# A change to a kernel

A Trainium2 kernel in Tile for eight cores. Each change is traced through the code before it is run; then its result is given, and at the end why.

## The inputs

From the reference program:

~~~python
kernel_name = 'mk_adj_resnorm_d2_adj_r2_eb3365'
~~~

The reference program's inputs, by name, type and shape, before any split over the cores:

~~~text
x: bfloat16 [3072, 128]
adj: bfloat16 [3072, 3072]
L0_gnn_w_h: bfloat16 [384, 128]
L0_gnn_w_hf: bfloat16 [256, 128]
L0_gnn_wq: bfloat16 [2, 128, 128]
L0_gnn_wk: bfloat16 [2, 128, 128]
L0_gnn_wv: bfloat16 [2, 128, 128]
L0_gnn_ffn_w: bfloat16 [2, 128, 128]
L0_gnn_ffn_b: bfloat16 [2, 128]
L1_gnn_W0: bfloat16 [3, 128, 128]
L1_gnn_b0: bfloat16 [128]
L1_gnn_W1: bfloat16 [3, 128, 128]
L1_gnn_b1: bfloat16 [128]
~~~

## The kernel

This version passes the check below.

~~~python
import concourse.bass as bass
from concourse import mybir
from concourse.masks import make_identity
BF = mybir.dt.bfloat16
F32 = mybir.dt.float32
ACT = mybir.ActivationFunctionType
ALU = mybir.AluOpType
R, T, P = 8, 3, 128
GROUPS = [list(range(8))]
ORDER = [(0, 0), (0, 1), (1, 0), (1, 1), (0, 2), (1, 2), (2, 0), (2, 1), (2, 2)]
ORDERED = {mybir.EngineType.PE, mybir.EngineType.Activation, mybir.EngineType.DVE, mybir.EngineType.Pool}
def input_shard_spec():
    return {"adj": (("core_a", "core_b", "hbm"), None)}
def kernel(tc, ins, outs):
    nc = tc.nc
    out = outs[0]
    with (
        tc.sbuf_pool(name="const", bufs=1) as cp,
        tc.sbuf_pool(name="work", bufs=2) as wp,
        tc.psum_pool(name="psum", bufs=2) as pp,
        tc.tile_pool(name="dram", bufs=1, space=bass.MemoryType.DRAM) as dp,
    ):
        Body(tc, nc, ins, out, cp, wp, pp, dp).run()
class Body:
    def __init__(self, tc, nc, ins, out, cp, wp, pp, dp):
        self.tc, self.nc, self.ins, self.out = tc, nc, ins, out
        self.cp, self.wp, self.pp, self.dp = cp, wp, pp, dp
    def c(self, shape, dt, name):
        return self.cp.tile(shape, dt, name=name, tag=name)
    def w(self, shape, dt, name, bufs=2):
        return self.wp.tile(shape, dt, name=name, tag=name, bufs=bufs)
    def bank(self, k, shape, dt, name):
        self.nps = getattr(self, "nps", 0) + 1
        return self.pp.tile(shape, dt, name=f"{name}_{self.nps}", tag=f"ps{self.nps}", bufs=1, offset=2048 * k)
    def big(self, shape, dt, name):
        self.kb = (getattr(self, "kb", -1) + 1) % len(self.slots)
        return self.bank(2 * self.slots[self.kb], shape, dt, name)
    def rot(self, shape, dt, name):
        self.kr = (getattr(self, "kr", -1) + 1) % len(self.rots)
        return self.bank(self.rots[self.kr], shape, dt, name)
    def att_ps(self, shape, dt, name):
        return self.bank(6, shape, dt, name)
    def misc(self, shape, dt, name="misc"):
        self.kmm = (getattr(self, "kmm", -1) + 1) % len(self.miscs)
        return self.bank(self.miscs[self.kmm], shape, dt, name)
    def m1(self, shape, dt, name):
        if self.late:
            self.km = 13 - getattr(self, "km", 6)
            return self.bank(self.km, shape, dt, name)
        return self.misc(shape, dt, name)
    def warm(self, n, rhs, lhs=None):
        ps = self.att_ps([P, 512], F32, "warm")
        for _ in range(n):
            self.nc.tensor.matmul(ps[:, :rhs.shape[-1]], rhs[:, :P] if lhs is None else lhs, rhs, start=True, stop=True)
    def load(self):
        nc, ins = self.nc, self.ins
        self.A = [self.c([P, 3072], BF, f"A{c}") for c in range(T)]
        adj = ins["adj"][:, :].rearrange("(p t) j -> p t j", t=T)
        self.xall = self.c([P, R, T, P], BF, "xall")
        x = ins["x"][:, :].rearrange("(r p t) f -> p r (t f)", r=R, t=T)
        xv = self.xall[:].rearrange("p r t f -> p r (t f)")
        sy, ac = nc.sync, nc.scalar
        for h, q in enumerate((sy, ac)):
            q.dma_start(out=xv[:, h * 4:(h + 1) * 4], in_=x[:, h * 4:(h + 1) * 4])
        self.wh = self.c([P, 3, P], BF, "wh")
        ac.dma_start(out=self.wh[:], in_=ins["L0_gnn_w_h"][:, :].rearrange("(i p) f -> p i f", p=P))
        self.whf = self.c([P, 2, P], BF, "whf")
        ac.dma_start(out=self.whf[:], in_=ins["L0_gnn_w_hf"][:, :].rearrange("(i p) f -> p i f", p=P))
        for h in range(2):
            sy.dma_start(out=self.A[0][:, h * 1536:(h + 1) * 1536], in_=adj[:, 0, h * 1536:(h + 1) * 1536])
        self.nat = {}
        sy.dma_start(out=self.A[1][:], in_=adj[:, 1, :])
        for n in ("wk", "wv", "wq", "ffn_w"):
            self.nat[n] = self.c([P, 2, P], BF, "nat_" + n)
            if n == "ffn_w":
                sy.dma_start(out=self.A[2][:], in_=adj[:, 2, :])
            sy.dma_start(out=self.nat[n][:], in_=ins["L0_gnn_" + n][:, :, :].rearrange("b o f -> o b f"))
        self.fb = self.c([1, 2, P], BF, "fb")
        sy.dma_start(out=self.fb[:], in_=ins["L0_gnn_ffn_b"][:, :].rearrange("(o b) f -> o b f", o=1))
        self.W = {}
        for l in range(2):
            self.W[l] = self.c([P, 3, P], BF, f"W{l}")
            sy.dma_start(out=self.W[l][:], in_=ins[f"L1_gnn_W{l}"][:, :, :].rearrange("k f o -> f k o"))
        self.bb = self.c([1, P], BF, "bb")
        sy.dma_start(out=self.bb[:], in_=ins["L1_gnn_b0"][:].rearrange("(o f) -> o f", o=1))
        sy.dma_start(out=self.b1[0:1, :], in_=ins["L1_gnn_b1"][:].rearrange("(o f) -> o f", o=1))
    def consts(self):
        nc = self.nc
        self.idb = self.c([P, P], BF, "idb")
        self.idf = self.c([P, P], F32, "idf")
        make_identity(nc, self.idb[:])
        make_identity(nc, self.idf[:])
        self.wz = self.c([P, P], BF, "wz")
        nc.vector.memset(self.wz[:], 0.5)
        self.mhalf = self.c([P, 1], F32, "mhalf")
        nc.vector.memset(self.mhalf[:], -0.5)
        self.mone = self.c([P, 1], F32, "mone")
        nc.vector.memset(self.mone[:], -1.0)
        self.xe = self.c([P, P + 1], F32, "xe")
        nc.vector.memset(self.xe[:, P:], (1e-6 * P) ** 0.5)
        self.ones = self.c([2, P], BF, "ones")
        nc.vector.memset(self.ones[:], 1.0)
        iot = self.c([P, 24], mybir.dt.int32, "iot")
        nc.gpsimd.iota(iot[:], pattern=[[1, 24]], base=0, channel_multiplier=0)
        self.iota = self.c([P, 24], F32, "iota")
        nc.gpsimd.tensor_copy(self.iota[:], iot[:])
        self.st = [self.c([P, 9], F32, f"st{i}") for i in range(2 * T)]
        for st in self.st:
            nc.gpsimd.memset(st[:, 6:8], 0.0)
            nc.gpsimd.memset(st[:, 8:9], 1e-5 * P)
        warm = self.c([P, 1], F32, "warmt")
        nc.scalar.activation(warm[:], self.mhalf[:], ACT.Tanh)
        self.warm(26, self.wz[:])
        pid = nc.scalar.partition_id()
        self.xl = self.c([P, T * P], BF, "xl")
        nc.scalar.copy(
            self.xl[:], self.xall[:].rearrange("p r t f -> p r (t f)")[:, bass.ds(pid, 1), :].rearrange("p o f -> p (o f)")
        )
    def setup(self):
        nc = self.nc
        V, S, PE = nc.vector, nc.scalar, nc.tensor
        G = self.att_ps([P, 512], F32, "G")
        for i in range(24):
            s = self.xall[:, i // 3, i % 3, :]
            PE.matmul(G[:, :P], s, s, start=(i == 0), stop=(i == 23))
        Gf = self.c([P, P], F32, "Gf")
        V.tensor_copy(Gf[:], G[:, :P])
        ps = self.rot([P, 3, P], BF, "xlps")
        for c in range(T):
            PE.transpose(ps[:, c, :], self.xl[:, c * P:(c + 1) * P], self.idb[:])
        xlT = self.c([P, 3, P], BF, "xlT")
        xlTf = self.c([P, 3, P], F32, "xlTf")
        S.copy(xlTf[:], ps[:])
        self.adj_quarter(0, 0)
        self.adj_quarter(0, 1)
        gx = self.rot([P, T * P], F32, "Gx")
        for c in range(T):
            PE.matmul(gx[:, c * P:(c + 1) * P], xlTf[:, c, :], Gf[:], start=True, stop=True)
        cn2 = self.c([P, T], F32, "cn2")
        rcn = self.c([P, T], F32, "rcn")
        for c in range(T):
            junk = self.w([P, P], F32, "junk")
            V.tensor_tensor_reduce(junk[:], gx[:, c * P:(c + 1) * P], self.xl[:, c * P:(c + 1) * P], 1.0, 0.0, ALU.mult, ALU.add, cn2[:, c:c + 1])
        nc.gpsimd.tensor_tensor(rcn[:], cn2[:], self.mhalf[:].to_broadcast([P, T]), ALU.pow)
        S.copy(xlT[:], ps[:])
        self.adj_quarter(0, 2)
        self.adj_quarter(0, 3)
        wps = self.rot([P, 4, P], BF, "wtps")
        for i, src in enumerate((self.whf[:, 0, :], self.whf[:, 1, :], self.wh[:, 1, :], self.wh[:, 2, :])):
            PE.transpose(wps[:, i, :], src, self.idb[:])
        wt = self.c([P, 4, P], BF, "wt")
        V.tensor_copy(wt[:], wps[:])
        self.xlT, self.wt = xlT, wt
        self.gxs = self.c([P, T, P], F32, "gxs")
        for c in range(T):
            S.mul(self.gxs[:, c, :], gx[:, c * P:(c + 1) * P], rcn[:, c:c + 1])
    def attw(self, b):
        nc, V = self.nc, self.nc.vector
        ps = self.rot([P, 3, P], BF, f"wt_{b}")
        for i, n in enumerate(("wk", "wv", "wq")):
            nc.tensor.transpose(ps[:, i, :], self.nat[n][:, b, :], self.idb[:])
        wqd = self.c([P, 2, 2, 64], BF, f"wqd{b}")
        wkd = self.c([P, 2, 2, 64], BF, f"wkd{b}")
        wv = self.c([P, P], BF, f"wv{b}")
        hd = [ps[:, i, :].rearrange("p (h d) -> p h d", h=2) for i in (0, 2)]
        for d in range(2):
            V.tensor_copy(wkd[:, :, d, :], hd[0])
        V.tensor_copy(wv[:], ps[:, 1, :])
        for d in range(2):
            V.tensor_copy(wqd[:, :, d, :], hd[1])
        self.wqd.append(wqd)
        self.wkd.append(wkd)
        self.wv.append(wv)
    def ffw(self):
        ps = self.rot([P, 2, P], BF, "ffps")
        for b in range(2):
            self.nc.tensor.transpose(ps[:, b, :], self.nat["ffn_w"][:, b, :], self.idb[:])
        ff = self.c([P, 2, P], F32, "ff")
        self.nc.vector.tensor_copy(ff[:], ps[:])
        self.ffT = [ff[:, b, :] for b in range(2)]
        yield
        ps = self.rot([P, 2], F32, "bbps")
        self.nc.tensor.matmul(ps[:, 0:1], self.bb[:], self.ones[0:1, 0:1], start=True, stop=True)
        self.nc.tensor.matmul(ps[:, 1:2], self.fb[:, 0, :], self.ones[0:1, 0:1], start=True, stop=True)
        self.b0T = self.c([P, 1], F32, "b0T")
        self.nc.vector.tensor_copy(self.b0T[:], ps[:, 0:1])
        self.nfb = self.c([P, 1], F32, "nfb")
        self.nc.vector.tensor_scalar(self.nfb[:], ps[:, 1:2], -1.0, None, ALU.mult)
        yield
        ps = self.rot([P, P], F32, "fbps")
        self.nc.tensor.matmul(ps[:], self.ones[0:1, :], self.fb[:, 1, :], start=True, stop=True)
        self.fbb = self.c([P, P], F32, "fbb")
        self.nfbb = self.c([P, P], F32, "nfbb")
        self.nc.vector.tensor_copy(self.fbb[:], ps[:])
        self.nc.vector.tensor_scalar(self.nfbb[:], ps[:], -1.0, None, ALU.mult)
        yield
        ctr = self.c([P, P], BF, "ctr")
        self.nc.gpsimd.tensor_scalar(ctr[:], self.idb[:], -1.0 / P, None, ALU.add)
        ps = self.rot([P, P], F32, "W2cps")
        self.nc.tensor.matmul(ps[:], ctr[:], self.W2x[0][:], start=True, stop=True)
        self.W2c = self.c([P, P], BF, "W2c")
        self.nc.vector.tensor_copy(self.W2c[:], ps[:])
        yield
    def adj_quarter(self, c, u):
        nc = self.nc
        A = self.A[c][:].rearrange("q (r p t) -> q r t p", r=R, t=T)
        if u == 0:
            self.adjT.append(self.c([P, R, T, P], BF, f"adjT{c}"))
        ps = self.rot([P, 2 * T, P], BF, "adjps")
        for i in range(2):
            for t in range(T):
                nc.tensor.transpose(ps[:, i * T + t, :], A[:, u * 2 + i, t, :], self.idb[:])
        dst = self.adjT[c][:, u * 2:u * 2 + 2, :, :].rearrange("p r t n -> p (r t) n")
        (nc.vector.tensor_copy if u % 2 and (c, u) != (2, 3) else nc.scalar.copy)(dst, ps[:])
    def y_part(self, c, hook=None):
        nc, PE = self.nc, self.nc.tensor
        Y = self.rot([P, P], F32, "Yps")
        for i in range(24):
            if i == 12 and hook:
                hook()
            if c == 0 and i == 12:
                Wps = self.rot([P, 2 * P], F32, "Wps")
                PE.matmul(Wps[:], self.wh[:, 0, :], self.wt[:, 0:2, :].rearrange("p a b -> p (a b)"), start=True, stop=True)
                self.Wf = self.c([P, 2 * P], F32, "Wf")
                nc.vector.tensor_copy(self.Wf[:], Wps[:])
            PE.matmul(Y[:], self.xall[:, i // T, i % T, :], self.adjT[c][:, i // T, i % T, :], start=(i == 0), stop=False)
        PE.matmul(Y[:], self.gxs[:, c, :], self.idf[:], start=False, stop=True)
        Yf = self.w([P, P], F32, "Yf")
        nc.vector.tensor_copy(Yf[:], Y[:])
        self.Yf[c] = Yf
    def f_part(self, c):
        nc, PE, V = self.nc, self.nc.tensor, self.nc.vector
        f0 = self.rot([P, P], F32, "f0")[:]
        PE.matmul(f0, self.wt[:, 2, :], self.xlT[:, c, :], start=True, stop=False)
        PE.matmul(f0, self.Wf[:, :P], self.Yf[c][:], start=False, stop=True)
        r0 = self.w([P, P], F32, "r0")
        V.tensor_scalar(r0[:], f0, 0.0, None, ALU.max)
        f12 = self.rot([P, 2, P], F32, "f12")
        f1, f2 = f12[:, 0, :], f12[:, 1, :]
        PE.matmul(f2, self.wt[:, 3, :], self.xlT[:, c, :], start=True, stop=True)
        PE.matmul(f1, self.Wf[:, P:], self.Yf[c][:], start=True, stop=True)
        t1 = self.w([P, P], F32, "t1")
        V.tensor_tensor(t1[:], r0[:], f1, ALU.mult)
        xh = self.w([P, P], BF, "xTh", bufs=3)
        V.tensor_tensor(xh[:], t1[:], f2, ALU.add)
        xT = self.c([P, P], F32, f"x0_{c}")
        V.tensor_tensor(xT[:], t1[:], f2, ALU.add)
        self.xT[c], self.xh[c] = xT, xh
    def send(self, dst, src, sem, pat):
        self.nsend += 1
        self.cc.remote_dma_broadcast_einops(dst, src, remote_sem=sem, repeat=pat, local_sem=self.s_loc)
        self.sent.append(src)
    def prepare(self, b, c):
        nc, V = self.nc, self.nc.vector
        xh = self.xh[c]
        kk = self.misc([P, 3 * P], F32, "kk")
        for h in range(2):
            nc.tensor.matmul(kk[:, h * P:(h + 1) * P], self.wkd[b][:, h, :, :].rearrange("p a d -> p (a d)"), xh[:], start=True, stop=True)
        nc.tensor.matmul(kk[:, 2 * P:], xh[:], self.wv[b][:], start=True, stop=True)
        kv = self.c([P, 3 * P], BF, f"kv{b}{c}")
        V.tensor_copy(kv[:], kk[:])
        self.send(self.KV[b][c][:], kv[:, :2 * P], self.s_kv[b][c], "R p f -> S p R f")
        self.cc.wait_inc(self.s_kv[b][c], 16, acquire=[self.KV[b][c][:]])
        self.send(self.VV[b][c][:], kv[:, 2 * P:], self.s_vv[b][c], "R p f -> S p R f")
        self.cc.wait_inc(self.s_vv[b][c], 16, acquire=[self.VV[b][c][:]])
        xlo = self.w([P, P], BF, "xTl")
        V.tensor_tensor(xlo[:], self.xT[c][:], xh[:], ALU.subtract)
        yield
        qps = self.misc([P, 2 * P], F32, "qps")
        for h in range(2):
            w = self.wqd[b][:, h, :, :].rearrange("p a d -> p (a d)")
            nc.tensor.matmul(qps[:, h * P:(h + 1) * P], w, xh[:], start=True, stop=False)
            nc.tensor.matmul(qps[:, h * P:(h + 1) * P], w, xlo[:], start=False, stop=True)
        QQ = self.c([P, 2 * P], BF, f"QQ{b}{c}")
        V.tensor_copy(QQ[:], qps[:])
        V.tensor_tensor(QQ[64:, :], qps[64:, :], QQ[64:, :], ALU.subtract)
        self.QQ[b, c] = QQ
        yield
    def epilogue(self, b, c, att):
        nc, V = self.nc, self.nc.vector
        last = (b, c) == (1, T - 1)
        cp = nc.scalar.copy if last else V.tensor_copy
        af = self.w([P, P], F32, "af")
        cp(af[:], att)
        if b == 0:
            xpb = self.w([P, P], F32, "xpb")
            V.tensor_scalar(xpb[:], self.xT[c][:], self.nfb[:], None, ALU.subtract)
        yield 2 if b else 3
        if last:
            self.km = 6
        ps = self.m1([P, P], F32, "aT")[:]
        nc.tensor.transpose(ps, af[:], self.idf[:])
        if last:
            z = self.m1([P, P], F32, "z")
            nc.tensor.matmul(z[:], self.ones[0:1, :], self.fb[:, b, :], start=True, stop=False)
        aT = self.w([P, P], F32, "aTs")
        cp(aT[:], ps)
        yield 1 if b else 2
        if not last:
            z = self.m1([P, P], F32, "z")
        if b == 0:
            nc.tensor.matmul(z[:], self.ffT[b], aT[:], start=True, stop=True)
            xh = self.w([P, P], BF, "xTh", bufs=3)
            V.scalar_tensor_tensor(xh[:], z[:], self.nfb[:], xpb[:], ALU.max, ALU.add)
            xT = self.c([P, P], F32, f"x1_{c}")
            V.scalar_tensor_tensor(xT[:], z[:], self.nfb[:], xpb[:], ALU.max, ALU.add)
            self.xT[c], self.xh[c] = xT, xh
            yield 2
            for _ in self.prepare(1, c):
                yield 2
            xp = self.m1([P, P], F32, "xn1ps")
            nc.tensor.transpose(xp[:], xT[:], self.idf[:])
            xn = self.c([P, P], F32, f"xn1_{c}")
            if c < T - 1:
                V.tensor_tensor(xn[:], xp[:], self.fbb[:], ALU.add)
            else:
                V.tensor_copy(xn[:], xp[:])
            self.xN[c] = xn
            return
        x = self.xe[:, :P] if last else self.c([P, P], F32, f"x2_{c}")
        zm = self.w([P, P], F32, "zm")
        junk = self.w([P, P], F32, "junk")
        fl2 = self.w([P, 1], F32, "fl2")
        rfl = self.w([P, 1], F32, "rfl")
        xb = self.c([P, P], BF, f"xb{c}")
        xn = self.w([P, P], F32, "xn")
        xs = self.c([P, 2 * P], BF, f"xns{c}")
        if last:
            nc.tensor.matmul(z[:], aT[:], self.ffT[b], start=False, stop=True)
            nc.scalar.activation(zm[:], z[:], ACT.Relu)
            nc.gpsimd.tensor_tensor(x[:], zm[:], self.xN[c][:], ALU.add)
            nc.scalar.activation(self.w([P, P + 1], F32, "junke")[:], self.xe[:], ACT.Square, accum_out=fl2[:])
            nc.gpsimd.tensor_tensor(rfl[:], fl2[:], self.mhalf[:], ALU.pow)
            yield 1
            nc.scalar.mul(xn[:], x[:], rfl[:])
        else:
            nc.tensor.matmul(z[:], aT[:], self.ffT[b], start=True, stop=True)
            V.tensor_tensor(zm[:], z[:], self.nfbb[:], ALU.max)
            V.tensor_tensor(x[:], zm[:], self.xN[c][:], ALU.add)
            V.tensor_tensor_reduce(junk[:], x[:], x[:], 1.0, 1e-6 * P, ALU.mult, ALU.add, fl2[:])
            nc.gpsimd.tensor_tensor(rfl[:], fl2[:], self.mhalf[:], ALU.pow)
            yield 3
            V.tensor_scalar(xn[:], x[:], rfl[:], None, ALU.mult)
        nc.gpsimd.tensor_copy(xb[:], x[:])
        yield 1 + c
        ps = self.m1([P, P], F32, "xnT")
        nc.tensor.transpose(ps[:], xn[:], self.idf[:])
        cp(xs[:, :P], ps[:])
        hi, lo = (x[:] for x in self.XN[c])
        self.send(hi, xs[:, :P], self.s_xn[c][0], "R p f -> S p R f")
        if c:
            self.cc.wait_inc(self.s_xn[c][0], 16, acquire=[hi])
        if last:
            yield 1
        V.tensor_tensor(xs[:, P:], ps[:], xs[:, :P], ALU.subtract)
        self.xns[c] = xs
        self.send(lo, xs[:, P:], self.s_xn[c][1], "R p f -> S p R f")
        if c:
            self.cc.wait_inc(self.s_xn[c][1], 16, acquire=[lo])
        else:
            self.cc.wait_inc(self.s_xn[c][1], 32, acquire=[hi, lo])
        self.send(self.XD[c * R * P:(c + 1) * R * P, :].rearrange("(r p) f -> r p f", r=R), xb[:], self.s_xd, "R p f -> S R p f")
        if last:
            self.cc.wait_inc(self.s_xd, 48, acquire=[self.XD[:, :]])
    def advance(self, g):
        d = next(g, None)
        if d is None:
            self.side.remove(g)
        else:
            self.due[g] = self.half + d
    def halfstep(self):
        self.half += 1
        for g in list(self.side):
            if self.due[g] <= self.half:
                self.advance(g)
    def score(self, un):
        nc = self.nc
        b, c, t, u = un
        sc = self.big([P, 4, 2, P], F32, "sc")
        for i in range(4):
            for h in range(2):
                nc.tensor.matmul(sc[:, i, h, :], self.KV[b][t][:, u * 4 + i, h * P:(h + 1) * P], self.QQ[b, c][:, h * P:(h + 1) * P], start=True, stop=True)
        S = self.w([P, 4, 2, P], BF, "S", bufs=4)
        nc.scalar.activation(S[:], sc[:], ACT.Tanh)
        return S
    def av(self, un, S):
        nc = self.nc
        b, c, t, u = un
        if (b, c) not in self.att:
            self.att[b, c] = self.bank(5 + (b + c) % 2, [P, P], F32, "att")
            self.seen[b, c] = 0
        att = self.att[b, c]
        for i in range(4):
            for h in range(2):
                k = self.seen[b, c]
                self.seen[b, c] += 1
                nc.tensor.matmul(
                    att[:, h * 64:(h + 1) * 64], S[:, i, h, :],
                    self.VV[b][t][:, u * 4 + i, h * 64:(h + 1) * 64],
                    start=(k == 0), stop=(k == 47), skip_group_check=True,
                )
        if self.seen[b, c] == 48:
            g = self.epilogue(b, c, att[:])
            self.side.append(g)
            self.advance(g)
    def unit(self):
        un = self.units.pop(0)
        self.pend.append((un, self.score(un)))
        self.halfstep()
        if len(self.pend) > 2:
            self.av(*self.pend.pop(0))
        self.halfstep()
    def fill(self, n, data, k=3):
        ps = self.bank(k, [P, 512], F32, "fill")
        for _ in range(n):
            self.nc.tensor.matmul(ps[:], self.idb[:], data[:, :512], start=True, stop=True)
    def attention(self):
        while len(self.units) > 1:
            self.unit()
        un = self.units.pop(0)
        self.pend.append((un, self.score(un)))
    def cos(self):
        nc, V = self.nc, self.nc.vector
        self.slots = [0, 1, 2]
        self.cand = [self.c([P, T, 8], F32, f"cand{c}") for c in range(T)]
        self.ci = [self.c([P, T, 8], mybir.dt.uint32, f"ci{c}") for c in range(T)]
        self.Zt = [self.c([P, T], F32, f"Zt{c}") for c in range(T)]
        self.kb = 1
        exs = [self.c([P, 1024], BF, f"ex{i}") for i in range(2)]
        def mm(i, ps, *parts):
            c, t = ORDER[i]
            lh, ll = self.xns[c][:, :P], self.xns[c][:, P:]
            hi, lo = self.XN[t]
            for part, u in parts:
                w = slice(u * 4, (u + 1) * 4)
                if part == "hi":
                    nc.tensor.matmul(ps[:, u, :], lh, hi[:, w, :], start=True, stop=False)
                    nc.tensor.matmul(ps[:, u, :], ll, hi[:, w, :], start=False, stop=False)
                else:
                    nc.tensor.matmul(ps[:, u, :], lh, lo[:, w, :], start=False, stop=True)
        def vmax(i, ps):
            c, t = ORDER[i]
            V.max(self.cand[c][:, t, :], ps[:].rearrange("p a b -> p (a b)"))
        def soft(i, ps):
            c, t = ORDER[i]
            nm = self.w([P, 1], F32, "nm")
            nc.scalar.mul(nm[:], self.cand[c][:, t, 0:1], -1.0)
            nc.scalar.activation(exs[i % 2][:], ps[:].rearrange("p a b -> p (a b)"), ACT.Exp, bias=nm[:], scale=1.0, accum_out=self.Zt[c][:, t:t + 1])
        def index(i, ps):
            c, t = ORDER[i]
            V.max_index(self.ci[c][:, t, :], self.cand[c][:, t, :], ps[:].rearrange("p a b -> p (a b)"))
        n = len(ORDER)
        ps = [None] * n
        def scan(i):
            ps[i] = self.big([P, 2, 512], F32, "cosps")
            mm(i, ps[i], ("hi", 0), ("hi", 1), ("lo", 0), ("lo", 1))
        def to(g, mark):
            while next(g) != mark:
                pass
        def zipped(gs, mark):
            gs = list(gs)
            while gs:
                for g in list(gs):
                    if next(g) == mark:
                        gs.remove(g)
        top = {c: self.top3(c) for c in range(T)}
        self.halfstep()
        while self.side:
            self.halfstep()
        scan(0)
        while self.pend:
            self.av(*self.pend.pop(0))
        (tail,) = self.side
        self.late = True
        vmax(0, ps[0])
        ps[1] = self.big([P, 2, 512], F32, "cosps")
        mm(1, ps[1], ("hi", 0))
        self.advance(tail)
        mm(1, ps[1], ("hi", 1), ("lo", 0), ("lo", 1))
        index(0, ps[0])
        self.advance(tail)
        soft(0, ps[0])
        self.advance(tail)
        scan(2)
        vmax(1, ps[1])
        index(1, ps[1])
        self.advance(tail)
        soft(1, ps[1])
        vmax(2, ps[2])
        index(2, ps[2])
        soft(2, ps[2])
        scan(3)
        self.advance(tail)
        vmax(3, ps[3])
        index(3, ps[3])
        soft(3, ps[3])
        g0, g1, g2 = (self.top3(c) for c in range(T))
        scan(4)
        vmax(4, ps[4])
        to(g0, "max")
        index(4, ps[4])
        to(g0, "rank")
        soft(4, ps[4])
        scan(5)
        vmax(5, ps[5])
        to(g0, "pos")
        for _ in range(2):
            next(g0)
        to(g1, "max")
        to(g0, "A")
        index(5, ps[5])
        to(g1, "rank")
        soft(5, ps[5])
        next(g0)
        to(g1, "pos")
        next(g0)
        next(g1)
        next(g1)
        to(g0, "B")
        to(g1, "A")
        scan(6)
        vmax(6, ps[6])
        next(g1)
        next(g0)
        next(g1)
        next(g0)
        to(g1, "B")
        to(g0, "C")
        scan(7)
        vmax(7, ps[7])
        soft(7, ps[7])
        scan(8)
        vmax(8, ps[8])
        next(g1)
        next(g0)
        to(g1, "C")
        index(6, ps[6])
        to(g2, "max")
        to(g0, "S")
        index(7, ps[7])
        soft(6, ps[6])
        to(g0, "D")
        to(g0, "E")
        to(g2, "rank")
        to(g2, "pos")
        index(8, ps[8])
        to(g2, "A")
        next(g1)
        to(g1, "S")
        to(g0, "F")
        soft(8, ps[8])
        self.mid = lambda mark: to(g1, mark)
        self.rest = lambda mark: to(g2, mark)
        self.both = lambda mark: zipped((g0, g1), mark)
    def top3(self, c):
        nc, V = self.nc, self.nc.vector
        cand, Zt = self.cand[c], self.Zt[c]
        cf = cand[:].rearrange("p t e -> p (t e)")
        v8 = self.w([P, 8], F32, "v8")
        V.max(v8[:], cf)
        yield "max"
        nv = self.w([P, 1], F32, "nv")
        nc.scalar.mul(nv[:], v8[:, 0:1], -1.0)
        wt = self.w([P, T], F32, "wtz")
        nc.scalar.activation(wt[:], cand[:, :, 0], ACT.Exp, bias=nv[:], scale=1.0)
        e3 = self.w([P, 3], F32, "e3")
        nc.scalar.activation(e3[:], v8[:, 0:3], ACT.Exp, bias=nv[:], scale=1.0)
        pos = self.w([P, 8], mybir.dt.uint32, "pos")
        V.max_index(pos[:], v8[:], cf)
        yield "rank"
        posf = self.w([P, 3], F32, "posf")
        ofs = self.w([P, 3], mybir.dt.uint32, "ofs")
        if c == T - 1:
            yield "pos"
        V.tensor_copy(posf[:], pos[:, 0:3])
        V.tensor_scalar(ofs[:], pos[:, 0:3], 24, 7, ALU.bitwise_and, ALU.logical_shift_left)
        if c < T - 1:
            yield "pos"
        ci = self.ci[c][:].rearrange("p t e -> p (t e)")
        nb, idxf = [], []
        def pick(k):
            junk = self.w([P, 24], F32, "junk24")
            idxf.append(self.w([P, 1], F32, f"idxf{k}"))
            V.scalar_tensor_tensor(junk[:], self.iota[:], posf[:, k:k + 1], ci, ALU.is_equal, ALU.mult, accum_out=idxf[k][:])
        def gather(k):
            idx = self.w([P, 1], mybir.dt.uint32, f"idx{k}")
            V.tensor_tensor(idx[:], idxf[k][:], ofs[:, k:k + 1], ALU.add)
            g = self.w([P, P], BF, f"nb{k}", bufs=3)
            nc.gpsimd.indirect_dma_start(
                out=g[:], out_offset=None, in_=self.XD[:, :],
                in_offset=bass.IndirectOffsetOnAxis(ap=idx[:], axis=0),
            )
            nb.append(g)
        pick(0)
        yield
        pick(1)
        yield
        gather(0)
        pick(2)
        yield
        gather(1)
        gather(2)
        yield "A"
        Z = self.w([P, 1], F32, "Z")
        jz = self.w([P, T], F32, "jz")
        V.tensor_tensor_reduce(jz[:], wt[:], Zt[:], 1.0, 0.0, ALU.mult, ALU.add, Z[:])
        yield
        rz = self.w([P, 1], F32, "rz")
        V.reciprocal(rz[:], Z[:])
        yield
        nrz = self.w([P, 1], F32, "nrz")
        nc.scalar.mul(nrz[:], rz[:], -1.0)
        cw = self.w([P, 3], F32, "cw")
        cs = self.w([P, 1], F32, "cs")
        nc.scalar.activation(cw[:], e3[:], ACT.Exp, bias=nrz[:], scale=rz[:], accum_out=cs[:])
        yield "B"
        rc = self.w([P, 1], F32, "rc")
        V.reciprocal(rc[:], cs[:])
        yield
        cwn = self.w([P, 3], F32, "cwn")
        V.tensor_scalar(cwn[:], cw[:], rc[:], None, ALU.mult)
        yield
        yield "N"
        dg = self.w([P, 3, P], BF, "dg", bufs=3)
        for k in range(3):
            nc.scalar.mul(dg[:, k, :], self.idb[:], cwn[:, k:k + 1])
        yield "C"
        own = self.bank((6, 7, 6)[c], [P, 3, P], F32, "yps")
        two = self.bank(5, [P, 3, P], F32, "ypsT") if c else own
        y, yT, up = own[:, 0, :], two[:, 1, :], two[:, 2, :]
        xl = self.xl[:, c * P:(c + 1) * P]
        nc.tensor.matmul(y[:], self.idb[:], xl, start=True, stop=False)
        for k in range(3):
            nc.tensor.matmul(y[:], dg[:, k, :], nb[k][:], start=False, stop=(k == 2))
        nc.tensor.matmul(yT[:], xl, self.idb[:], start=True, stop=False)
        for k in range(3):
            nc.tensor.matmul(yT[:], nb[k][:], dg[:, k, :], start=False, stop=(k == 2))
        ys = self.w([P, P], BF, "ysT")
        mv, rs = yield from self.stats(self.st[c], y, lambda: nc.scalar.copy(ys[:], yT[:]))
        yield "S"
        nc.tensor.matmul(up[:], ys[:], self.W2c[:], start=True, stop=True)
        yield "D"
        u = self.c([P, P], BF, f"u0{c}")
        nc.scalar.mul(u[:], up[:], rs[:])
        self.send(self.U[0][c][:], u[:], self.s_u[0][c], "R p f -> S p R f")
        self.cc.wait_inc(self.s_u[0][c], 16, acquire=[self.U[0][c][:]])
        yield "E"
        xb = self.w([P, P], BF, "xcb", bufs=3)
        V.tensor_scalar(xb[:], y[:], mv[:, 0:1], rs[:], ALU.subtract, ALU.mult)
        yield
        x1 = self.c([P, P], F32, f"xr_{c}")
        V.tensor_scalar(x1[:], y[:], mv[:, 0:1], rs[:], ALU.subtract, ALU.mult)
        self.x1[c] = x1
        yield "F"
        ps = self.bank((3, 4, 7)[c], [P, P], BF, "xcT")
        nc.tensor.transpose(ps[:], xb[:], self.idb[:])
        xT = self.c([P, P], BF, f"xcT0{c}")
        nc.scalar.copy(xT[:], ps[:])
        self.xcT[0][c] = xT
        yield "G"
    def stats(self, st, y, also):
        nc, V = self.nc, self.nc.vector
        V.bn_stats(st[:, 0:6], y[:])
        also()
        yield
        mv = self.w([P, 2], F32, "mv", bufs=3)
        V.bn_aggr(mv[:], st[:])
        rs = self.w([P, 1], F32, "rs", bufs=3)
        nc.gpsimd.tensor_tensor(rs[:], mv[:, 1:2], self.mhalf[:], ALU.pow)
        yield
        return mv, rs
    def conv_in(self, l, c, xT):
        nc = self.nc
        self.xcT[l][c] = xT
        up = self.bank((6, 7, 6)[c], [P, P], F32, "ups")
        nc.tensor.matmul(up[:], xT[:], self.W2x[l][:], start=True, stop=True)
        u = self.c([P, P], BF, f"u{l}{c}")
        nc.scalar.copy(u[:], up[:])
        self.send(self.U[l][c][:], u[:], self.s_u[l][c], "R p f -> S p R f")
        self.cc.wait_inc(self.s_u[l][c], 16, acquire=[self.U[l][c][:]])
    def accs(self, base):
        return [dict(ps=self.bank(base + c, [P, P], F32, "acc"), n=0) for c in range(T)]
    def mm(self, a, l, r, last):
        self.nc.tensor.matmul(a["ps"][:], l, r, start=(a["n"] == 0), stop=last)
        a["n"] += 1
    def extra(self, a, pairs):
        for l, r in pairs:
            self.mm(a, l, r, False)
    def parts(self, acc, src, transposed, *order):
        for c, t in order:
            for r in range(R):
                a, s = self.adjT[c][:, r, t, :], src[t][:, r, :]
                l, m = (s, a) if transposed else (a, s)
                self.mm(acc[c], l, m, t == T - 1 and r == R - 1)
    def l1(self):
        nc, V = self.nc, self.nc.vector
        W, U, Y = self.W, self.U, self.Y
        x0, x1 = self.xcT
        def fin_y(l, c, acc):
            y = self.c([P, P], BF, f"yy{l}{c}")
            nc.scalar.copy(y[:], acc[c]["ps"][:])
            self.send(Y[l][c][:], y[:], self.s_y[l][c], "R p f -> S p R f")
            self.cc.wait_inc(self.s_y[l][c], 16, acquire=[Y[l][c][:]])
        def elu(c, acc):
            a = acc[c]["ps"][:]
            e = self.w([P, P], F32, "elu", bufs=3)
            nc.scalar.activation(e[:], a, ACT.Exp, bias=self.b0T[:], scale=1.0)
            e2 = self.w([P, P], F32, "elu2", bufs=3)
            V.tensor_scalar(e2[:], e[:], 1.0, -1.0, ALU.min, ALU.add)
            hT = self.c([P, P], BF, f"xcT1{c}")
            V.scalar_tensor_tensor(hT[:], a, self.b0T[:], e2[:], ALU.add, ALU.max)
            return hT
        def out(c, acc):
            a = acc[c]["ps"][:]
            e = self.w([P, P], F32, "elu", bufs=3)
            nc.scalar.activation(e[:], a, ACT.Exp, bias=self.mone[:], scale=1.0)
            yield
            h = self.w([P, P], F32, "hh", bufs=3)
            V.scalar_tensor_tensor(h[:], e[:], 1.0, a, ALU.min, ALU.max)
            yield
            y = self.w([P, P], F32, "yo", bufs=3)
            V.tensor_tensor(y[:], h[:], self.x1[c][:], ALU.add)
            yield
            st = self.st[T + c]
            V.bn_stats(st[:, 0:6], y[:])
            yield
            mv = self.w([P, 2], F32, "mv3", bufs=3)
            V.bn_aggr(mv[:], st[:])
            rs = self.w([P, 1], F32, "rs3", bufs=3)
            nc.gpsimd.tensor_tensor(rs[:], mv[:, 1:2], self.mhalf[:], ALU.pow)
            yield
            yield
            o = self.c([P, P], BF, f"o{c}")
            V.tensor_scalar(o[:], y[:], mv[:, 0:1], rs[:], ALU.subtract, ALU.mult)
            self.send(self.O[:, :, c, :], o[:], self.s_o[c], "R p f -> S p R f")
            self.cc.wait_inc(self.s_o[c], 16, acquire=[self.O[:, :, c, :]])
            yield
        A = self.accs(0)
        self.parts(A, U[0], False, (0, 0), (1, 0))
        self.mid("D")
        self.fill(3, self.A[0], 4)
        self.parts(A, U[0], False, (2, 0))
        self.fill(4, self.A[0], 4)
        self.rest("B")
        self.rest("N")
        self.mid("E")
        self.rest("C")
        self.rest("S")
        self.mid("F")
        self.rest("D")
        self.rest("E")
        self.parts(A, U[0], False, (0, 1), (1, 1))
        self.both("G")
        self.parts(A, U[0], False, (2, 1))
        for c in (0, 1):
            self.extra(A[c], [(x0[c][:], W[0][:, 1, :])])
        self.rest("F")
        self.parts(A, U[0], False, (0, 2))
        fin_y(0, 0, A)
        self.rest("G")
        self.parts(A, U[0], False, (1, 2))
        fin_y(0, 1, A)
        self.extra(A[2], [(x0[2][:], W[0][:, 1, :])])
        self.parts(A, U[0], False, (2, 2))
        fin_y(0, 2, A)
        B = self.accs(3)
        for c in range(T):
            self.extra(B[c], [(self.W02[0][:], x0[c][:])])
        self.parts(B, Y[0], True, (0, 0), (0, 1), (0, 2))
        h0 = elu(0, B)
        self.parts(B, Y[0], True, (1, 0), (1, 1), (1, 2))
        self.conv_in(1, 0, h0)
        h1 = elu(1, B)
        self.parts(B, Y[0], True, (2, 0), (2, 1), (2, 2))
        self.conv_in(1, 1, h1)
        h2 = elu(2, B)
        C = self.accs(0)
        for c in range(2):
            self.extra(C[c], [(x1[c][:], W[1][:, 1, :])])
        self.parts(C, U[1], False, (0, 0), (1, 0))
        self.conv_in(1, 2, h2)
        self.extra(C[2], [(x1[2][:], W[1][:, 1, :])])
        self.parts(C, U[1], False, (2, 0), (0, 1), (1, 1), (2, 1), (0, 2))
        fin_y(1, 0, C)
        self.parts(C, U[1], False, (1, 2))
        fin_y(1, 1, C)
        self.parts(C, U[1], False, (2, 2))
        fin_y(1, 2, C)
        D = self.accs(3)
        for c in range(T):
            self.extra(D[c], [
                (x1[c][:], self.W02[1][:]), (self.ones[:], self.b1[:]),
            ])
        self.parts(D, Y[1], False, (0, 0), (0, 1), (0, 2))
        g = [out(c, D) for c in range(T)]
        next(g[0])
        self.parts(D, Y[1], False, (1, 0), (1, 1), (1, 2))
        next(g[1])
        self.parts(D, Y[1], False, (2, 0), (2, 1), (2, 2))
        for i in (0, 0, 0, 0, 0, 1, 1, 0, 1, 1, 1, 2, 2, 2, 1):
            next(g[i])
        ov = self.out[:, :].rearrange("(r p t) f -> p r t f", r=R, t=T)
        nc.sync.dma_start(out=ov[:, :, 0:2, :], in_=self.O[:, :, 0:2, :])
        for _ in g[2]:
            pass
        nc.sync.dma_start(out=ov[:, :, 2, :], in_=self.O[:, :, 2, :])
    def run(self):
        nc, tc = self.nc, self.tc
        self.xT, self.xh, self.xN, self.QQ, self.xns, self.x1 = {}, {}, {}, {}, {}, {}
        self.fy, self.Yf, self.att, self.side = {}, {}, {}, []
        self.xcT = [{}, {}]
        self.seen = {}
        self.late = False
        self.due, self.half = {}, 0
        self.miscs = [7, 6]
        self.slots, self.rots = [0, 1], [0, 1, 2, 3, 4, 5]
        self.units = [(b, c, t, u) for b in range(2) for c, t in ORDER for u in range(2)]
        self.pend = []
        self.KV = [[self.c([P, R, 2 * P], BF, f"KV{b}{t}") for t in range(T)] for b in range(2)]
        self.VV = [[self.c([P, R, P], BF, f"VV{b}{t}") for t in range(T)] for b in range(2)]
        self.XN = [[self.c([P, R, P], BF, f"XN{t}{i}") for i in range(2)] for t in range(T)]
        self.XD = self.dp.tile([T * R * P, P], BF, name="XD")
        self.U = [[self.c([P, R, P], BF, f"U{l}{t}") for t in range(T)] for l in range(2)]
        self.Y = [[self.c([P, R, P], BF, f"Y{l}{t}") for t in range(T)] for l in range(2)]
        self.O = self.c([P, R, T, P], BF, "O")
        bufs = [x[:] for b in (*self.KV, *self.VV) for x in b] + [x[:] for g in self.XN for x in g] + [self.XD[:, :]]
        bufs += [x[:] for g in (*self.U, *self.Y) for x in g] + [self.O[:]]
        self.b1 = self.c([2, P], BF, "b1")
        nc.vector.memset(self.b1[:], 1.0)
        self.load()
        with tc.manual_schedule(engines=ORDERED):
            self.consts()
            with tc.collective(replica_groups=GROUPS, shared_outs=bufs, sems=34) as cc:
                self.cc = cc
                s = iter(cc.sems)
                self.s_kv = [[next(s) for _ in range(T)] for _ in range(2)]
                self.s_vv = [[next(s) for _ in range(T)] for _ in range(2)]
                self.s_xn = [(a := next(s), next(s) if t else a) for t in range(T)]
                self.s_xd = next(s)
                self.s_u = [[next(s) for _ in range(T)] for _ in range(2)]
                self.s_y = [[next(s) for _ in range(T)] for _ in range(2)]
                self.s_o = [next(s) for _ in range(T)]
                self.s_loc = next(s)
                self.nsend, self.sent = 0, []
                self.body()
                cc.wait_inc(
                    self.s_loc, self.nsend * nc.gpsimd.remote_dma_broadcast_local_sem_inc,
                    acquire_for_writing=self.sent, block_collective=True,
                )
    def body(self):
        nc = self.nc
        self.adjT, self.wqd, self.wkd, self.wv = [], [], [], []
        self.setup()
        p = [self.prepare(0, c) for c in range(T)]
        self.y_part(0)
        self.adj_quarter(1, 0)
        self.f_part(0)
        self.attw(0)
        self.adj_quarter(1, 1)
        self.adj_quarter(1, 2)
        next(p[0])
        self.adj_quarter(1, 3)
        self.y_part(1)
        self.adj_quarter(2, 0)
        self.f_part(1)
        next(p[0])
        self.adj_quarter(2, 1)
        self.adj_quarter(2, 2)
        next(p[1])
        self.adj_quarter(2, 3)
        self.rots = [4, 5]
        self.unit()
        self.y_part(2, lambda: self.unit())
        self.unit()
        self.rots = [4, 6]
        self.miscs = [7]
        next(p[1])
        self.f_part(2)
        self.rots = [4]
        self.unit()
        self.miscs = [4]
        next(p[2])
        self.miscs = [7]
        self.unit()
        self.W02, self.W2x = [], []
        for l in range(2):
            n = self.c([P, P], BF, f"W02{l}")
            nc.gpsimd.tensor_tensor(n[:], self.W[l][:, 0, :], self.W[l][:, 2, :], ALU.subtract)
            self.W02.append(n)
            n = self.c([P, P], BF, f"W2x{l}")
            nc.gpsimd.tensor_scalar(n[:], self.W[l][:, 2, :], 2.0, None, ALU.mult)
            self.W2x.append(n)
        self.attw(1)
        ff = self.ffw()
        for g in (ff, ff, ff, p[2], ff):
            self.unit()
            next(g)
        self.miscs = [4, 7]
        self.attention()
        self.rots = [4, 5]
        self.cos()
        self.l1()
~~~

## The check

Each version is built for the chip and then run in the instruction-level simulator with its race detector on. The run must end, and the outputs must be finite and agree with the reference within bounds. A version can fail by a data race, a semaphore race, a deadlock, NaN or inf, wrong values, a read of memory that it has not written, or a refusal by the build. The simulator fills memory that was never written with NaN and refuses most reads of bytes that still belong to an earlier tile. Tile gives a tile its slot at its first write; tiles of one tag take their slots in the order in which the code first writes them, while other ready work may be reordered; a deadlock over slots is found when the kernel is built.

## Change 1, to the kernel above

~~~diff
--- before.py
+++ after.py
@@ -164,7 +164,7 @@
         wv = self.c([P, P], BF, f"wv{b}")
         hd = [ps[:, i, :].rearrange("p (h d) -> p h d", h=2) for i in (0, 2)]
         for d in range(2):
-            V.tensor_copy(wkd[:, :, d, :], hd[0])
+            (V.tensor_copy if b else nc.scalar.copy)(wkd[:, :, d, :], hd[0])
         V.tensor_copy(wv[:], ps[:, 1, :])
         for d in range(2):
             V.tensor_copy(wqd[:, :, d, :], hd[1])
@@ -231,13 +231,13 @@
     def f_part(self, c):
         nc, PE, V = self.nc, self.nc.tensor, self.nc.vector
         f0 = self.rot([P, P], F32, "f0")[:]
+        f12 = self.rot([P, 2, P], F32, "f12")
+        f1, f2 = f12[:, 0, :], f12[:, 1, :]
         PE.matmul(f0, self.wt[:, 2, :], self.xlT[:, c, :], start=True, stop=False)
+        PE.matmul(f2, self.wt[:, 3, :], self.xlT[:, c, :], start=True, stop=True)
         PE.matmul(f0, self.Wf[:, :P], self.Yf[c][:], start=False, stop=True)
         r0 = self.w([P, P], F32, "r0")
         V.tensor_scalar(r0[:], f0, 0.0, None, ALU.max)
-        f12 = self.rot([P, 2, P], F32, "f12")
-        f1, f2 = f12[:, 0, :], f12[:, 1, :]
-        PE.matmul(f2, self.wt[:, 3, :], self.xlT[:, c, :], start=True, stop=True)
         PE.matmul(f1, self.Wf[:, P:], self.Yf[c][:], start=True, stop=True)
         t1 = self.w([P, P], F32, "t1")
         V.tensor_tensor(t1[:], r0[:], f1, ALU.mult)
@@ -860,28 +860,29 @@
         self.adj_quarter(1, 2)
         next(p[0])
         self.adj_quarter(1, 3)
+        next(p[0])
         self.y_part(1)
         self.adj_quarter(2, 0)
         self.f_part(1)
-        next(p[0])
+        self.rots = [4, 5]
         self.adj_quarter(2, 1)
+        self.unit()
         self.adj_quarter(2, 2)
         next(p[1])
         self.adj_quarter(2, 3)
-        self.rots = [4, 5]
         self.unit()
+        next(p[1])
         self.y_part(2, lambda: self.unit())
-        self.unit()
         self.rots = [4, 6]
         self.miscs = [7]
-        next(p[1])
+        self.unit()
         self.f_part(2)
         self.rots = [4]
+        self.unit()
         self.unit()
         self.miscs = [4]
         next(p[2])
         self.miscs = [7]
-        self.unit()
         self.W02, self.W2x = [], []
         for l in range(2):
             n = self.c([P, P], BF, f"W02{l}")
@@ -892,7 +893,7 @@
             self.W2x.append(n)
         self.attw(1)
         ff = self.ffw()
-        for g in (ff, ff, ff, p[2], ff):
+        for g in (ff, ff, p[2], ff, ff):
             self.unit()
             next(g)
         self.miscs = [4, 7]
~~~

### Trace

1. The hunks in order.
   - `attw`: for `b == 0`, the two `wkd` copies move from VectorE to ScalarE; PSUM tile `wt_0`, SBUF tile `wkd0`.
   - `f_part`: `f12` is taken from `rot` before the first `f0` matmul, and the `f2` matmul comes between the two `f0` matmuls.
   - `body`, first block: the second `next(p[0])` moves before `y_part(1)`; `self.rots = [4, 5]` moves before `adj_quarter(2, 1)`; one `unit()` follows that quarter; the second `next(p[1])` moves before `y_part(2)`; the units around `f_part(2)` and `next(p[2])` shift. Banks 0 to 7 are touched.
   - The `ff`/`p[2]` list: `p[2]` moves from fourth to third.

2. `attw(0)`. `nc.scalar.copy(wkd[:, :, d, :], hd[0])` reads bf16 PSUM and writes bf16 SBUF. The Trainium skill's PSUM page allows ScalarE reads of any dtype at element-aligned addresses. `nc` is bound in the method's first line. ScalarE and VectorE now both read one bank, and the same page makes concurrent reads of one bank a collision; the Tile notes say same-bank accesses of two engines on one tile are serialized. `wt_0` is one tile, so this closes.

3. `f_part`. Can `f0` and `f12` fall on one bank? They are consecutive `rot` calls over lists of at least two entries: [0..5] for c = 0, the same for c = 1, [4, 6] for c = 2. The banks differ, so the `start=True` of `f2` does not clear `f0`'s bits.

4. Now the bank counter `kr`. In `setup`: xlps 0, quarters (0,0) 1 and (0,1) 2, Gx 3, quarters (0,2) 4 and (0,3) 5, wtps 0. In `body`: Yps of `y_part(0)` 1, Wps 2, quarter (1,0) 3, f0 4, f12 5, `attw(0)` 0, quarters (1,1) 1, (1,2) 2, (1,3) 3, Yps of `y_part(1)` 4, quarter (2,0) 5, f0 0, f12 1.

5. With `self.rots = [4, 5]` set here: quarter (2,1) gives (1+1)%2 = 0, bank 4; quarter (2,2) gives 1, bank 5; quarter (2,3) gives 0, bank 4; `y_part(2)` gives 1, so `Y` sits in bank 5. `score` uses slots [0, 1], banks 0 to 3, and is clear of this.

6. Which unit is the hook? Unit 1 follows quarter (2,1) and unit 2 follows quarter (2,3), so `pend` holds two. The hook at `i == 12` runs unit 3; `pend` becomes 3, and `if len(self.pend) > 2` calls `av` on unit 1, (0,0,0,0). That allocates `self.bank(5 + (b + c) % 2, ...)`, which is bank 5.

7. Is `Y` still live then? Matmuls 0 to 11 have been issued; 12 to 23, the `gxs` matmul with `stop=True` and `V.tensor_copy(Yf[:], Y[:])` all follow the hook in code order. `Y` and `att` have distinct tags but the same offset, 2048*5, so `att`'s first write needs `Y` released, and that release depends on all of `Y`'s accessors.

8. Could PE run the rest of `Y` first? `with tc.manual_schedule(engines=ORDERED)` lists `EngineType.PE`, so matmuls keep code order. The first `att` matmul waits for `Y`'s release; `Y`'s remaining matmuls stand behind it on PE; the VectorE copy that ends `Y` waits for them. The cycle is closed.

9. Did the previous order have this? There `Y` also lands in bank 5 (quarters at 2, 3, 4, then 5%2 = 1). One unit preceded `y_part(2)`, the hook was the second, and the third, with the first `av`, came after `Yf` was copied. The added earlier unit breaks that.

10. The remaining places. `QQ[0,0]` exists before unit 1 through the second `next(p[0])`, and `KV[0][1]` is sent before unit 3. Unit 5, (0,1,0,0), has `QQ[0,1]` from the moved `next(p[1])`. `f_part(2)` uses banks 4 and 6, while `att` of c = 1 first appears at unit 7, later. `p[2]`'s second step still precedes unit 13, the first to use `QQ[0,2]`.

11. Weighing: the bank 5 cycle is on every schedule, because PE order is fixed and the bank arithmetic is static. It is met while slots are assigned, before any value is computed. If the two tiles were instead aliased silently, `att`'s `start=True` would spoil `Y`, but slot allocation makes the wait the expected form. The forecast is a deadlock found at build.

Verdict before the run: it deadlocks (chance of passing: 3 in 100).

### Result

The version deadlocked.

~~~text
concourse.bass_interp.DeadlockException: Deadlock detected!
Tile att_34_594 (needed by I-595, InstMatmult from kernel.py::397) is waiting for a slot of tag 'ps34' of pool 'psum' (bufs=1); live tiles on the bytes of that tag's free slots: Yps_32_570.
If tiles on the same bytes must be live at the same time, give one of them other bytes, for example with offset= or a larger ring window.
Core 0, ins I-596, InstMatmult from kernel.py::397 deadlocked waiting for instruction I-595, InstMatmult from kernel.py::397 to start in instruction I-596
Core 0, ins I-597, InstMatmult from kernel.py::397 deadlocked waiting for instruction I-596, InstMatmult from kernel.py::397 to start in instruction I-597
Core 0, ins I-601, InstMatmult from kernel.py::397 deadlocked waiting for instruction I-599, InstMatmult from kernels/tile_own_7
~~~

## Trying a fix

Steps 5 to 9 found this fault: att_34_594, first written by I-595, waits for tag ps34 on bank 5, where Yps_32_570 is live. The message is cut in its last line. The repair tried here puts Y off bank 5 and keeps the earlier unit; bank 4 is free once quarter (2,3) is copied.

~~~diff
--- before.py
+++ after.py
@@ -873,4 +873,5 @@
         self.unit()
         next(p[1])
+        self.rots = [4]
         self.y_part(2, lambda: self.unit())
         self.rots = [4, 6]
~~~

Y takes bank 4, so att finds bank 5 free once quarter (2,2) is copied, and score stays on banks 0 to 3. The counter is then 0, so with [4, 6] f0 falls on bank 6, after the qps of p[1], and f12 on bank 4, after the Yf copy; both waits end in earlier work. Bank 6 is next needed by the seventh unit. A second fault among the moved steps is the remaining risk, and it seems small. Chance of passing: 91 in 100.

The patched version passed the check.

The pass confirms that with `Y` on bank 4 the hook's `att` gets bank 5 and no second fault shows; the patched version was not run on a chip. The patch cures the fault and keeps every hunk of the change. With it, `Y` waits for the copy of quarter (2,3), and `f2`, on bank 4, for the `Yf` copy. No run tested the other hunks alone.

## Why change 1 failed

The rule comes from the code and the message: two tiles on one offset cannot both be live, and PE keeps code order under `manual_schedule(engines=ORDERED)`. With PE kept in code order, a tile that PE first writes in a hook inside an open accumulation therefore needs a bank other than the accumulator's.

The passing kernel also put `Y` in bank 5 and used the hook, but there the hook was unit 2, so the first `av` came after the `Yf` copy.

On a chip. The build stops while the instructions are being ordered, so no program exists and nothing reaches a chip.

The trace in hindsight. The forecast was right. Steps 4 to 8 decided it: the `kr` arithmetic, the count of `pend` at the hook, and PE order. The result settles the doubt left in step 11, that the two tiles might be aliased silently: the builder waits. Step 9 rightly blames the added earlier unit, which makes the hook the third unit instead of the second. Steps 2, 3 and 10 clear other edits that the patched version keeps and passes with.

To carry over. When a unit of work is moved or added ahead of a hook that runs inside an open accumulation, recount what the hook now triggers, and check that no tile it first writes shares a fixed bank with the tile still open on an engine kept in code order.
